# Cross-attention, causal self-attention and a gated expert feed-forward layer

A Trainium2 kernel in raw Bass, and a series of changes to it. Each change is traced through the code, then its result is given.

The kernel runs cross-attention over 16 batches, then causal self-attention over eight batch pairs, then a gated feed-forward layer with eight experts. Each engine has its own instruction stream, and named semaphores carry every dependency between engines. The tensor engine writes matmul results to eight PSUM banks, listed as `bank = scores + outT + maxs + misc`. The vector and scalar engines read these banks into SBUF, and the gpsimd engine works only on SBUF tiles such as `k_heads`. In the self-attention part each pair passes through `attend`, `turn_attention`, `weigh_values`, `turn_output` and `project_output`, with the stages of different pairs interleaved in one loop after `attend(0)`.

## The inputs

The reference program's inputs, by name, type and shape:

~~~text
x: float32 [16, 56, 128]
ctx_1024: float32 [16, 1500, 128]
mask_BxSxS2_bf1: bool [16, 56, 1500]
L0_xattn_Wq: float32 [16, 128, 64]
L0_xattn_Wk: float32 [16, 128, 64]
L0_xattn_Wv: float32 [16, 128, 64]
L0_xattn_Wo: float32 [1024, 128]
L0_ffn_ln1_w: float32 [128]
L0_ffn_ln2_w: float32 [128]
L0_ffn_wq: float32 [128, 128]
L0_ffn_wk: float32 [128, 64]
L0_ffn_wv: float32 [128, 64]
L0_ffn_wo: float32 [128, 128]
L0_ffn_router_w: float32 [128, 8]
L0_ffn_w_gate: float32 [8, 128, 448]
L0_ffn_w_up: float32 [8, 128, 448]
L0_ffn_w_down: float32 [8, 448, 128]
~~~

## The kernel

This version passes the check below. Parts that the changes do not touch are left out, as marked.

~~~python
from contextlib import ExitStack
import concourse.bass as bass
from concourse import mybir
ALU = mybir.AluOpType
ACT = mybir.ActivationFunctionType
AX_X = mybir.AxisListType.X
F32 = mybir.dt.float32
F32R = mybir.dt.float32r
BF16 = mybir.dt.bfloat16
I32 = mybir.dt.int32
U8 = mybir.dt.uint8
B, SQ, D = 16, 56, 128
SK = 1500
H, DH = 16, 64
KT = 125
NT = SK // KT
HALF = H // 2 * SQ
COLS = H * SQ
UNITS = 2 * NT
SUMS = UNITS - 2
KV = 8
SMALL = 12
HA, DA, E, M = 16, 8, 8, 448
MT = 112
NM = M // MT
STEPS = E * 2 * NM
NA, LAG_E = 4, 3
AW = 2 * (2 * DA + 2)
SPLIT_AT = (2, 3, 5)
RMS_EPS = 1e-6
SCALE_A = float(1.0 / DA ** 0.5)
NP = 6
LAG = 3
PAIRS = B // 2
ROW2 = 64
ROWS = ROW2 + SQ
CH = 500
NCH = SK // CH
HP = H // 2
MAXES = HP * NCH
BIG = 2.0 ** 100
SCALE = float(1.0 / SQ ** 0.5)
LN_EPS = 1e-5
SPLIT_V = 512
MAX_COUNT = ((0, 0, 0, 0, 1, 1, 2, 2, 2, 2, 1, 2, 1, 1, 2, 1, 2, 1, 1, 2, 0, 0, 0, 0),
             (0, 0, 0, 0, 0, 1, 2, 1, 2, 2, 1, 2, 1, 2, 2, 1, 2, 1, 2, 2, 0, 0, 0, 0))
MAX_AT = [[range(sum(c[:u]), sum(c[:u + 1])) for u in range(UNITS)] for c in MAX_COUNT]
RSQRT_SEED, NEWTON_STEPS = 0x5F3759DF, 3
GSETS = 6
FOLD_AT, DEN_AT, PROJECT_AT, TURN_AT = (1, 2, 3, 4), 8, (9, 11, 12, 14, 16, 17, 19, 21), 21
TURN_ROWS_AT, QK_AT = 17, (19, 20, 21, 22)
QK_BANKS = (5, 6, 7, 4)
HEADS_FOLD = 4
HEADS_OUT = 2
def xattn_ffn_kernel(nc: bass.Bass, t, out):
    ctx, cross = ExitStack(), ExitStack()
    with ctx:
        def kept(name, shape, dtype=F32):
            return ctx.enter_context(nc.sbuf_tensor(name, shape, dtype))
        def sb(name, shape, dtype=F32):
            return cross.enter_context(nc.sbuf_tensor(name, shape, dtype))
        def sem(name):
            return ctx.enter_context(nc.semaphore(name))
# ... lines 64 to 91 left out
        def by_batch(i):
            return (sb(f"kT_hi{i}", [D, SK], F32R), sb(f"kT_lo{i}", [D, SK], F32R), sb(f"bias_k{i}", [ROW2 + HP, SK], F32R),
                    sb(f"shift{i}", [ROW2 + HP, COLS], F32R), sb(f"q_hi{i}", [D, COLS], F32R),
                    sb(f"q_lo{i}", [D, COLS], F32R), sb(f"v_hi{i}", [KT, NT * D], F32R), sb(f"v_lo{i}", [KT, NT * D], F32R))
# ... lines 96 to 145 left out
        def bank(name):
            return ctx.enter_context(nc.psum_tensor(name, [128, 512], F32))
# ... lines 148 to 174 left out
        s_sum = sem("s_sum")
        s_den, s_inv, s_o = sem("s_den"), sem("s_inv"), sem("s_o")
        s_y, s_y_add = sem("s_y"), sem("s_y_add")
        s_out = sem("s_out")
        s_small, s_mixed = sem("s_small"), sem("s_mixed")
        s_cast, s_twice = sem("s_cast"), sem("s_twice")
        s_zn, s_hT, s_hT_sb = sem("s_zn"), sem("s_hT"), sem("s_hT_sb")
        s_qk, s_rope, s_v, s_v_sb = sem("s_qk"), sem("s_rope"), sem("s_v"), sem("s_v_sb")
        s_kh, s_att, s_att_sub, s_att_exp = sem("s_kh"), sem("s_att"), sem("s_att_sub"), sem("s_att_exp")
        s_attT, s_attT_sb, s_ao, s_ao_sb = sem("s_attT"), sem("s_attT_sb"), sem("s_ao"), sem("s_ao_sb")
        s_aoT, s_aoT_sb, s_wo, s_z = sem("s_aoT"), sem("s_aoT_sb"), sem("s_wo"), sem("s_z")
        s_z2, s_zn2, s_h2, s_h_hi, s_h_lo = sem("s_z2"), sem("s_zn2"), sem("s_h2"), sem("s_h_hi"), sem("s_h_lo")
        s_h2_sb = sem("s_h2_sb")
        s_logits, s_lmax, s_lexp, s_gates = sem("s_logits"), sem("s_lmax"), sem("s_lexp"), sem("s_gates")
        s_gT, s_gT_hi, s_gT_lo = sem("s_gT"), sem("s_gT_hi"), sem("s_gT_lo")
        s_up_raw = [sem(f"s_up_raw{i}") for i in range(2)]
        s_down_raw = [sem(f"s_down_raw{i}") for i in range(2)]
        s_w_hi, s_w_lo = sem("s_w_hi"), sem("s_w_lo")
        s_gc, s_gc_sb = sem("s_gc"), sem("s_gc_sb")
        s_gate, s_up, s_silu, s_upw, s_actf = sem("s_gate"), sem("s_up"), sem("s_silu"), sem("s_upw"), sem("s_actf")
        s_act_hi, s_act_lo, s_down = sem("s_act_hi"), sem("s_act_lo"), sem("s_down")
        s_moe_set = sem("s_moe_set")
        s_moeT, s_moe, s_res, s_final = sem("s_moeT"), sem("s_moe"), sem("s_res"), sem("s_final")
        block = ctx.enter_context(nc.Block())
        @block.sync
        def _(sp):
            sp.wait_ge(s_set, 1)
            for half in range(2):
                sp.dma_start(x_rows[ROW2 * half:ROW2 * half + SQ, :, :],
                             t["x"].rearrange("(t two) q d -> two q t d", two=2)[half]).then_inc(s_x, 16)
            for w, name in ((wq, "wqT"), (wk, "wkT")):
                sp.dma_start(w, t[name]).then_inc(s_wqk, 16)
            for c, name in ((ident, "ident"), (row_sel, "row_sel")):
                sp.dma_start(c[:], t[name]).then_inc(s_const, 16)
            sp.dma_start(pair_sel[ROW2:ROW2 + HP], t["pair_sel"]).then_inc(s_const, 16)
            def load(b):
                sp.dma_start(raw_kT[:], t["ctxT"][b]).then_inc(s_raw_kT, 16)
                for half in range(2):
                    sp.dma_start(raw_mask[SQ * half:SQ * half + SQ], t["mask"][b]).then_inc(s_raw_mask, 16)
                sp.dma_start(raw_v[:], t["ctx"][b]).then_inc(s_raw_v, 16)
            load(0)
            for w, name in ((wv, "wvT"), (wo, "wo")):
                sp.dma_start(w, t[name]).then_inc(s_wvo, 16)
            sp.wait_ge(s_bias_k, NCH)
            for n, w in attn_w.items():
                sp.dma_start(w[:], t[f"attn_{n}"]).then_inc(s_small, 16)
            for c, name in ((router, "router"), (ln_w, "ln_w"), (cos_t, "cos"), (sin_t, "sin"),
                            (head_sel, "head_sel"), (v_sel, "v_sel")):
                sp.dma_start(c[:], t[name]).then_inc(s_small, 16)
            with sp.Fori(1, B) as b:
                sp.wait_ge(s_kT_lo, NCH * b)
                sp.dma_start(raw_kT[:], t["ctxT"][bass.ds(b, 1)].rearrange("o p n -> (o p) n")).then_inc(s_raw_kT, 16)
                sp.wait_ge(s_v_lo, NCH * b)
                sp.dma_start(raw_v[:], t["ctx"][bass.ds(b, 1)].rearrange("o p n -> (o p) n")).then_inc(s_raw_v, 16)
                for half in range(2):
                    sp.dma_start(raw_mask[SQ * half:SQ * half + SQ],
                                 t["mask"][bass.ds(b, 1)].rearrange("o p n -> (o p) n")).then_inc(s_raw_mask, 16)
            sp.wait_ge(s_o, 2 * B - 2)
            for c, name in ((causal_f, "causal"), (rank_tri, "rank_tri"), (expert_sel_f, "expert_sel")):
                sp.dma_start(c[:], t[name]).then_inc(s_mixed, 16)
            for e in range(E):
                if e >= 2:
                    sp.wait_ge(s_w_lo, 3 * (e - 1))
                sp.dma_start(up_raw[e % 2][:], t["w_up"][e]).then_inc(s_up_raw[e % 2], 16)
                sp.dma_start(down_raw[e % 2][:], t["w_down"][e]).then_inc(s_down_raw[e % 2], 16)
            for c in range(2):
                sp.wait_ge(s_final, c + 1)
                for half in range(2):
                    sp.dma_start(out.rearrange("(t two) q d -> two q t d", two=2)[half][:, 4 * c:4 * c + 4],
                                 z[ROW2 * half:ROW2 * half + SQ, 4 * c:4 * c + 4, :]).then_inc(s_out, 16)
            sp.wait_ge(s_out, 64)
        @block.tensor
        def _(pe):
            banks = scores + outT
            def fold_weights(which, g):
                w1, w2, loaded = ((wq, wk, s_wqk), (wv, wo, s_wvo))[which]
                pe.wait_ge(loaded, 32)
                if which:
                    pe.wait_ge(s_folded, g + 1)
                for k in range(HEADS_FOLD):
                    mm = nc.tensor.matmul(banks[g][:, k * D:(k + 1) * D], w1[:, HEADS_FOLD * g + k, :],
                                          w2[:, HEADS_FOLD * g + k, :], start=True, stop=True)
                mm.then_inc(s_fold, 1)
            def fold_queries(pair, g):
                if g == 0:
# ... lines 260 to 262 left out
                for k in range(HEADS_FOLD):
                    mm = nc.tensor.matmul(misc[g % 2][:, k * ROWS:(k + 1) * ROWS], a_w[:, HEADS_FOLD * g + k, :], xq[:],
                                          start=True, stop=True)
                mm.then_inc(s_q, 1)
            def max_scores(b, q, d, first=False):
                c, r = d // HP, d % HP
# ... lines 269 to 278 left out
            def turn_maxima(b):
                pe.wait_ge(s_max_all, b + 1)
                nc.tensor.matmul(misc[0][ROW2:ROW2 + HP, 0:2 * SQ], max_all[:], ident[0:2 * SQ, 0:2 * SQ],
                                 start=True, stop=True).then_inc(s_maxT, 1)
# ... lines 283 to 297 left out
            def weigh(b, q, u, first):
# ... lines 299 to 302 left out
                if j == 0 and not first:
                    pe.wait_ge(s_o, 2 * b - 1 + half)
                pe.wait_ge(s_p_lo, UNITS * b + u + 1)
                nc.tensor.matmul(out_, v_hi[q][:, vs], p_hi[u % NP][:], start=(j == 0), stop=False)
                nc.tensor.matmul(out_, v_hi[q][:, vs], p_lo[u % NP][:], start=False, stop=False)
                nc.tensor.matmul(out_, v_lo[q][:, vs], p_hi[u % NP][:], start=False, stop=(j == NT - 1)) \
                    .then_inc(s_pv, 1)
            def denominators(b, q):
                pe.wait_ge(s_sum, SUMS * (b + 1))
                for h in range(H):
                    mm = nc.tensor.matmul(misc[1][ROW2 * q:ROW2 * q + SQ, h:h + 1], sums[q][:, h * SQ:(h + 1) * SQ],
                                          ones[0:KT, 0:1], start=True, stop=True)
                mm.then_inc(s_den, 1)
            def project(pair, g):
                if g == 1:
                    pe.wait_ge(s_inv, 2 * pair + 2)
                elif g > 1:
                    pe.wait_ge(s_y_add, H * pair + HEADS_OUT * (g - 1))
                for k in range(HEADS_OUT):
                    h = HEADS_OUT * g + k
                    mm = nc.tensor.matmul(misc[g % 2][0:ROWS, k * D:(k + 1) * D], o_pair[:, h, 0:ROWS], b_w[:, h, :],
                                          start=True, stop=True)
                mm.then_inc(s_y, 1)
            def step(b, q, pair=0, first=False, last=False):
                for u in range(UNITS):
                    score(b, q, u, first)
                    if u >= LAG:
                        weigh(b, q, u - LAG, first)
                    elif not first:
                        weigh(b - 1, 1 - q, UNITS - LAG + u, False)
                    if not last:
                        if u in FOLD_AT and q == 1:
                            fold_queries(pair + 1, FOLD_AT.index(u))
                        for d in MAX_AT[q][u]:
                            max_scores(b + 1, 1 - q, d)
                    if u == DEN_AT and not first:
                        denominators(b - 1, 1 - q)
                    if u in PROJECT_AT and q == 0 and not first:
                        project(pair, PROJECT_AT.index(u))
                    if u == TURN_AT and not last:
                        turn_maxima(b + 1)
                    if u == TURN_ROWS_AT and last:
                        turn_rows(0, s_zn, s_hT)
                    if u in QK_AT and last:
                        query_key(0, QK_AT.index(u))
            bank = scores + outT + maxs + misc
            def turn_rows(c, done, sem_):
                for i in range(4 * c, 4 * c + 4):
                    pe.wait_ge(done, i + 1)
                    mm = nc.tensor.transpose(bank[4 + c][:, i % 4 * 128:i % 4 * 128 + 128], zn[:, i, :], ident[:])
                mm.then_inc(sem_, 1)
            def query_key(c, k):
                if k == 0:
                    pe.wait_ge(s_small, 16 * SMALL)
                    pe.wait_ge(s_hT_sb, c + 1)
                if c and k == 1:
                    pe.wait_ge(s_v_sb, 2)
                nc.tensor.matmul(bank[QK_BANKS[k]][:], attn_w[("q", "q_turned", "k", "k_turned")[k]][:],
                                 hT[:, 512 * c:512 * c + 512], start=True, stop=True).then_inc(s_qk, 1)
            for g in range(len(banks)):
                fold_weights(0, g)
            pe.wait_ge(s_const, 48)
            for i in range(PAIRS):
                pe.wait_ge(s_xn, i + 1)
                mm = nc.tensor.transpose(maxs[i // 4][:, (i % 4) * D:(i % 4) * D + D], xn[:, i, :], ident[:])
                if i % 4 == 3:
                    mm.then_inc(s_xT, 1)
            for g in range(2):
                fold_weights(1, g)
            pe.wait_ge(s_folded, len(banks))
# ... lines 373 to 389 left out
            def batch(tile, b):
                return tile[:, ROW2 * b:ROW2 * b + SQ]
            def values(c):
                pe.wait_ge(s_twice, 2 * (c + 1))
                if c:
                    pe.wait_ge(s_rope, 12)
                for b in range(8 * c, 8 * c + 8):
                    mm = nc.tensor.matmul(bank[6 + b // 4 % 2][0:2 * SQ, b % 4 * D:b % 4 * D + D],
                                          hT_twice[:, b, :], attn_w["v"][:], start=True, stop=True)
                    if b % 4 == 3:
                        mm.then_inc(s_v, 1)
            def attend(i):
                if i < 2:
                    pe.wait_ge((s_p, s_o)[i], (UNITS * B, 2 * B)[i])
                    pe.wait_ge(s_cast, 2)
                else:
                    pe.wait_ge(s_att_sub, i - 1)
                for h in range(2):
                    b = 2 * i + h
                    pe.wait_ge(s_kh, b + 1)
                    for c in range(2):
                        o = bank[2 * (i % 2) + c][ROW2 * h:ROW2 * h + SQ, 0:HALF]
                        nc.tensor.matmul(o, batch(qT, b), k_heads[b % 4][:, HP * c:HP * (c + 1), :],
                                         start=True, stop=False)
                        mm = nc.tensor.matmul(o, ident_b[:], causal[:, c * HALF:(c + 1) * HALF], start=False, stop=True)
                mm.then_inc(s_att, 1)
            def turn_attention(i):
                pe.wait_ge(s_att_exp, i + 1)
                if i:
                    pe.wait_ge(s_attT_sb, 2 * i)
                for hp in range(HA // 2):
                    mm = nc.tensor.transpose(bank[4 + hp // 4][0:2 * SQ, hp % 4 * ROWS:hp % 4 * ROWS + ROWS],
                                             att[i % 3][0:ROWS, 2 * hp:2 * hp + 2, :], ident[0:ROWS, 0:ROWS])
                mm.then_inc(s_attT, 1)
            def weigh_values(i):
                pe.wait_ge(s_attT_sb, 2 * (i + 1))
                pe.wait_ge(s_v_sb, 4)
                pe.wait_ge(s_v_ones, 1)
                if i:
                    pe.wait_ge(s_ao_sb, i)
                for hp in range(HA // 2):
                    mm = nc.tensor.matmul(bank[6][0:ROWS, AW * hp:AW * (hp + 1)], attT[i % 2][:, hp, :],
                                          v_heads[:, 2 * i:2 * i + 2, hp, :], start=True, stop=True)
                mm.then_inc(s_ao, 1)
            def turn_output(i):
                pe.wait_ge(s_ao_sb, i + 1)
                if i:
                    pe.wait_ge(s_z, i)
                nc.tensor.transpose(bank[7][:, 0:ROWS], ao[i % 2][0:ROWS, :], ident[0:ROWS, 0:ROWS]).then_inc(s_aoT, 1)
            def project_output(i):
                pe.wait_ge(s_aoT_sb, i + 1)
                nc.tensor.matmul(bank[7][0:ROWS, 128:256], aoT[i % 2][:], attn_w["o"][:], start=True, stop=True) \
                    .then_inc(s_wo, 1)
            pe.wait_ge(s_rope, 6)
            denominators(B - 1, 1)
            pe.wait_ge(s_o, 2 * B)
            for g in range(H // HEADS_OUT):
                if g == 4:
                    attend(0)
                project(PAIRS - 1, g)
            for i in range(PAIRS + 3):
                if i == 1:
                    attend(1)
                    pe.wait_ge(s_y_add, H * PAIRS)
                    values(0)
                    turn_rows(1, s_zn, s_hT)
                    for k in range(4):
                        query_key(1, k)
                    values(1)
                elif 1 < i < PAIRS:
                    attend(i)
                if 3 <= i:
                    turn_output(i - 3)
                if 1 <= i <= PAIRS:
                    turn_attention(i - 1)
                if 3 <= i:
                    project_output(i - 3)
                if 2 <= i <= PAIRS + 1:
                    weigh_values(i - 2)
            for c in range(2):
                turn_rows(c, s_zn2, s_h2)
            for i in range(PAIRS):
                pe.wait_ge(s_h2_sb, i // 4 + 1)
                mm = nc.tensor.matmul(bank[6][0:ROWS, E * i:E * i + E], hT[:, 128 * i:128 * i + ROWS], router[:],
                                      start=True, stop=True)
            mm.then_inc(s_logits, 1)
            def columns(tile, half):
                return tile[:, half * 512:half * 512 + 512].rearrange("p (b n) -> p b n", n=ROW2)[:, :, 0:SQ]
            def spread_gates(e, half):
                pe.wait_ge(s_gT_lo, 2)
                if 2 * e + half >= 1:
                    pe.wait_ge(s_gc_sb, 2 * e + half)
# ... lines 482 to 511 left out
            def turn_back(c):
# ... lines 513 to 515 left out
                for k in range(4):
                    mm = nc.tensor.transpose(bank[7 - c][0:ROWS, D * k:D * (k + 1)],
                                             moeT[:, 128 * (4 * c + k):128 * (4 * c + k) + ROWS], ident[:])
                mm.then_inc(s_moe, 1)
            hidden(0)
            hidden(1)
            pe.wait_ge(s_gates, 1)
            for i in range(PAIRS):
                mm = nc.tensor.transpose(bank[4 + i // 4][0:E, i % 4 * 128:i % 4 * 128 + ROWS], gates[0:ROWS, i, :],
                                         ident[0:ROWS, 0:ROWS])
                if i % 4 == 3:
                    mm.then_inc(s_gT, 1)
            spread_gates(0, 0)
            for n in range(2, STEPS + LAG_E):
# ... lines 530 to 537 left out
        def _(act):
            banks = scores + outT
            def take_weights(which, g):
                act.wait_ge(s_fold, len(banks) * which + g + 1)
                nc.scalar.copy((a_w, b_w)[which][:, HEADS_FOLD * g:HEADS_FOLD * (g + 1), :], banks[g][:]) \
                    .then_inc(s_folded, 1)
            def split_keys(b, q, c):
                if c == 0:
                    act.wait_ge(s_raw_kT, 16 * (b + 1))
                nc.scalar.copy(kT_hi[q][:, c * CH:(c + 1) * CH], raw_kT[:, c * CH:(c + 1) * CH]).then_inc(s_kT_hi, 1)
            def split_values(b, q, c):
                if c == 0:
                    act.wait_ge(s_raw_v, 16 * (b + 1))
                nc.scalar.copy(v_hi[q][:, c * SPLIT_V:(c + 1) * SPLIT_V], raw_v[:, c * SPLIT_V:(c + 1) * SPLIT_V]) \
                    .then_inc(s_v_hi, 1)
            def mask_rows(b, c):
                if c == 0:
                    act.wait_ge(s_raw_mask, 32 * (b + 1))
                nc.scalar.activation(bias_rows[:, c * CH:(c + 1) * CH], raw_mask[:, c * CH:(c + 1) * CH], ACT.Copy,
                                     bias=-BIG, scale=BIG).then_inc(s_bias_rows, 1)
# ... lines 558 to 562 left out
            def take_queries(pair, g):
                act.wait_ge(s_q, 4 * pair + g + 1)
                hs = slice(HEADS_FOLD * SQ * g, HEADS_FOLD * SQ * (g + 1))
                folded = misc[g % 2][:, 0:HEADS_FOLD * ROWS].rearrange("p (h n) -> p h n", h=HEADS_FOLD)
                nc.scalar.copy(q_hi[0][:, hs].rearrange("p (h n) -> p h n", n=SQ), folded[:, :, 0:SQ]).then_inc(s_q_hi, 1)
                nc.scalar.copy(q_next[:, hs].rearrange("p (h n) -> p h n", n=SQ), folded[:, :, ROW2:ROWS]) \
                    .then_inc(s_q_next, 1)
            def take_next_queries(half):
                hs = slice(half * HALF, (half + 1) * HALF)
                nc.scalar.copy(q_hi[1][:, hs], q_next[:, hs]).then_inc(s_q_hi, 1)
            def exponentials(b, u, first):
                act.wait_ge(s_scores, UNITS * b + u + 1)
                nc.scalar.activation(p_hi[u % NP][:], scores[u % 2][0:KT, 0:HALF], ACT.Exp, scale=SCALE)
                if not (first and u < NP):
                    w = (u - NP) % UNITS
                    act.wait_ge(s_sum, SUMS * (b if u >= NP else b - 1) + (w - 1 if w >= 2 else w + 1))
                nc.scalar.activation(p[u % NP][:], scores[u % 2][0:KT, 0:HALF], ACT.Exp, scale=SCALE).then_inc(s_p, 1)
            def take_output(b, q, half):
                act.wait_ge(s_pv, UNITS * b + UNITS - 1 + half)
                nc.scalar.copy(o_pair[:, HP * half:HP * (half + 1), ROW2 * q:ROW2 * q + SQ],
                               outT[half][:, 0:HALF].rearrange("p (h n) -> p h n", h=HP)).then_inc(s_o, 1)
            def step(b, q, pair=0, first=False, last=False):
                n = 1 - q
                for u in range(UNITS):
                    exponentials(b, u, first)
                    if u in (LAG - 2, LAG - 1) and not first:
                        take_output(b - 1, n, u - LAG + 2)
                    if last:
                        continue
                    if u in (0, 5, 7):
                        split_keys(b + 1, n, (0, 5, 7).index(u))
                    if u in (2, 3, 4, 5) and q == 1:
                        take_queries(pair + 1, u - 2)
                    if u in (3, 4) and q == 0:
                        take_next_queries(u - 3)
                    if u in (0, 6, 8):
                        mask_rows(b + 1, (0, 6, 8).index(u))
                    if u in (9, 10, 11):
                        mask_keys(b + 1, n, u - 9)
                    if u in (13, 15, 17):
                        split_values(b + 1, n, (u - 13) // 2)
# ... lines 604 to 628 left out
            def twice(c):
                act.wait_ge(s_hT_sb, c + 1)
                for k in range(2):
                    nc.scalar.copy(hT_twice[:, 8 * c:8 * c + 8, SQ * k:SQ * k + SQ],
                                   hT[:, 512 * c:512 * c + 512].rearrange("p (b n) -> p b n", n=ROW2)[:, :, 0:SQ]) \
                        .then_inc(s_twice, 1)
            twice(0)
            act.wait_ge(s_small, 16 * SMALL)
            nc.scalar.copy(v_heads[:, :, :, 2 * DA:], v_sel[:].rearrange("p (h two d) -> p h two d", two=2, d=DA)[:, :, :, 0]
                           .unsqueeze(1).to_broadcast([2 * SQ, B, HA // 2, 2])).then_inc(s_v_ones, 1)
            act.wait_ge(s_mixed, 48)
            nc.scalar.copy(causal[:], causal_f[:]).then_inc(s_cast, 1)
            nc.scalar.copy(ident_b[:], ident[0:SQ, 0:SQ]).then_inc(s_cast, 1)
            nc.scalar.copy(expert_sel[:], expert_sel_f[:]).then_inc(s_cast, 1)
            def exponentials_a(i):
                act.wait_ge(s_att_sub, i + 1)
                nc.scalar.activation(att[i % 3][0:ROWS], att[i % 3][0:ROWS], ACT.Exp, scale=SCALE_A).then_inc(s_att_exp, 1)
            def take_attT(i):
                act.wait_ge(s_attT, i + 1)
                if i >= 2:
                    act.wait_ge(s_ao, i - 1)
                for c in range(2):
                    nc.scalar.copy(attT[i % 2][:, 4 * c:4 * c + 4, :],
                                   bank[4 + c][0:2 * SQ, 0:4 * ROWS].rearrange("p (h n) -> p h n", h=4)) \
                        .then_inc(s_attT_sb, 1)
            def take_aoT(i):
                act.wait_ge(s_aoT, i + 1)
                if i >= 2:
                    act.wait_ge(s_wo, i - 1)
                nc.scalar.copy(aoT[i % 2][:], bank[7][:, 0:ROWS]).then_inc(s_aoT_sb, 1)
            for i in range(PAIRS + 3):
                if i == 1:
                    twice(1)
                if 3 <= i:
                    take_aoT(i - 3)
                if i < PAIRS:
                    exponentials_a(i)
                if 1 <= i <= PAIRS:
                    take_attT(i - 1)
            def split_expert(e, k):
                act.wait_ge((s_up_raw, s_up_raw, s_down_raw)[k][e % 2], 16 * (e // 2 + 1))
                if e >= 2:
                    act.wait_ge(s_down if k == 2 else s_up, 2 * NM * (e - 1))
                if k < 2:
                    nc.scalar.copy(up_hi[e % 2][:, k, :], up_raw[e % 2][:, k, :]).then_inc(s_w_hi, 1)
                else:
                    nc.scalar.copy(down_hi[e % 2][:], down_raw[e % 2][:]).then_inc(s_w_hi, 1)
            def take_gates(e, half):
                n = 2 * e + half
                act.wait_ge(s_gc, n + 1)
                if n >= 2:
                    act.wait_ge(s_upw, NM * (n - 1))
                nc.scalar.copy(gate_cols[n % 2][:], bank[6][0:MT, 0:HALF]).then_inc(s_gc_sb, 1)
            def silu_of(n):
                act.wait_ge(s_gate, n + 1)
                if n >= NA:
                    act.wait_ge(s_actf, n - NA + 1)
                nc.scalar.activation(silu[n % NA][:], bank[n % 2][0:MT, 0:HALF], ACT.Silu).then_inc(s_silu, 1)
            def high(n):
                act.wait_ge(s_actf, n + 1)
                if n >= NA:
                    act.wait_ge(s_down, n - NA + 1)
                nc.scalar.copy(act_hi[n % NA][:], act_f[n % NA][:]).then_inc(s_act_hi, 1)
            def take_sum(c):
                act.wait_ge(s_moe_set, 1)
# ... lines 694 to 698 left out
            for c in range(2):
                act.wait_ge(s_h2_sb, c + 1)
                nc.scalar.copy(h_hi[:, 512 * c:512 * c + 512], hT[:, 512 * c:512 * c + 512]).then_inc(s_h_hi, 1)
            act.wait_ge(s_lmax, 1)
            nc.scalar.activation(gates[0:ROWS], gates[0:ROWS], ACT.Exp).then_inc(s_lexp, 1)
# ... lines 704 to 722 left out
        def _(dve):
# ... lines 724 to 726 left out
            def then(ins, *more):
                for x in (ins, *more):
                    chained[0] += 1
                    x.then_inc(s_step, 1)
                dve.wait_ge(s_step, chained[0])
            def rsqrt_seed(v, y, a):
                vi, yi, ai = (w.bitcast(I32) for w in (v, y, a))
                then(nc.vector.tensor_scalar(ai, vi, 1, None, ALU.logical_shift_right))
                then(nc.vector.tensor_scalar(yi, ai, -1, RSQRT_SEED, ALU.mult, ALU.add))
            def newton(v, y, a):
                then(nc.vector.scalar_tensor_tensor(out=a, in0=y, scalar=-0.5, in1=y, op0=ALU.mult, op1=ALU.mult))
                then(nc.vector.tensor_tensor(a, a, v, ALU.mult))
                then(nc.vector.scalar_tensor_tensor(out=y, in0=a, scalar=1.5, in1=y, op0=ALU.add, op1=ALU.mult))
            def rsqrt(v, y, a):
                rsqrt_seed(v, y, a)
                for _ in range(NEWTON_STEPS):
                    newton(v, y, a)
            def variances(first, end):
                then(*[nc.vector.bn_aggr(moments[:, i, :], stats[:, i, :]) for i in range(first, end)])
                then(nc.vector.tensor_scalar(nrm[:, 0, first:end], moments[:, first:end, 1], LN_EPS, None, ALU.add))
# ... lines 747 to 771 left out
            def split_next_queries(half):
                hs = slice(half * HALF, (half + 1) * HALF)
                nc.vector.tensor_tensor(q_lo[1][:, hs], q_next[:, hs], q_hi[1][:, hs], ALU.subtract).then_inc(s_q_lo, 1)
# ... lines 775 to 785 left out
            def join_maxima(b):
                dve.wait_ge(s_max_used, MAXES * (b + 1))
                nc.vector.tensor_reduce(max_all[:], max_part[:], AX_X, ALU.max).then_inc(s_max_all, 1)
# ... lines 789 to 796 left out
            def split_probabilities(b, u, first):
                dve.wait_ge(s_p, UNITS * b + u + 1)
                nc.vector.tensor_tensor(p_lo[u % NP][:], p[u % NP][:], p_hi[u % NP][:], ALU.subtract) \
                    .then_inc(s_p_lo, 1)
# ... lines 801 to 805 left out
            def add_heads(pair, g, last=False):
                rows = x_rows[0:ROWS, bass.ds(pair, 1), :].rearrange("p o n -> p (o n)")
                if last:
                    dve.wait_ge(s_y, H // HEADS_OUT * pair + g + 1)
                for k in range(HEADS_OUT):
                    h = HEADS_OUT * g + k
# ... lines 812 to 815 left out
                    ins = nc.vector.scalar_tensor_tensor(
                        out=rows if h == H - 1 else y_rows[0:ROWS, :], in0=misc[g % 2][0:ROWS, k * D:(k + 1) * D],
                        scalar=inv[0:ROWS, h:h + 1], in1=y_rows[0:ROWS, :] if h else rows,
                        op0=ALU.mult, op1=ALU.add)
                    ins.then_inc(s_y_add, 1)
            mean_sq, inv_rms = nrm[:, 2, :], nrm[:, 3, :]
            def layernorm(first, end):
                then(*[nc.vector.tensor_scalar(z[:, i, :], x_rows[:, i, :], moments[:, i, 0:1], nrm[:, 1, i:i + 1],
                                               ALU.subtract, ALU.mult) for i in range(first, end)])
            def squares(first, end):
                for i in range(first, end):
                    nc.vector.tensor_tensor_reduce(out=zn[:, i, :], in0=z[:, i, :], in1=z[:, i, :], scale=1.0,
                                                   scalar=0.0, op0=ALU.mult, op1=ALU.add,
                                                   accum_out=nrm[:, 2, i:i + 1]).then_inc(s_square, 1)
            def mean_squares(first, end):
                then(nc.vector.tensor_scalar(mean_sq[:, first:end], mean_sq[:, first:end], 1.0 / D, RMS_EPS,
                                             ALU.mult, ALU.add))
            def rmsnorm(first, end, sem_):
                for i in range(first, end):
                    nc.vector.tensor_scalar(zn[:, i, :], z[:, i, :], nrm[:, 3, i:i + 1], None, ALU.mult).then_inc(sem_, 1)
            bank = scores + outT + maxs + misc
            def take_turned(which, c, done, sem_):
                dve.wait_ge(done, c + 1)
                nc.vector.tensor_scalar(hT[:, 512 * c:512 * c + 512], bank[4 + c][:], ln_w[:, which:which + 1], None,
                                        ALU.mult).then_inc(sem_, 1)
            def rotate(c, k):
                dst, at = (qT, kT)[k], 6 * c + 3 * k
                dve.wait_ge(s_qk, 4 * c + 2 * k + 2)
                for j, (o, table) in enumerate(((turn_a, cos_t), (turn_b, sin_t))):
                    if at:
                        dve.wait_ge(s_rope, at)
                    nc.vector.tensor_tensor(o[:].rearrange("p (b n) -> p b n", n=ROW2),
                                            bank[QK_BANKS[2 * k + j]][:].rearrange("p (b n) -> p b n", n=ROW2),
                                            table[:].unsqueeze(1).to_broadcast([D, 8, ROW2]), ALU.mult) \
                        .then_inc(s_rope, 1)
                dve.wait_ge(s_rope, at + 2)
                nc.vector.tensor_tensor(dst[:, 512 * c:512 * c + 512], turn_a[:], turn_b[:], ALU.add).then_inc(s_rope, 1)
            def norms_step(u):
                done = PAIRS - 1
# ... lines 855 to 883 left out
            def step(b, q, pair=0, first=False, last=False):
                n = 1 - q
                for u in range(UNITS):
                    if u == 0 and q == 1 and not last:
                        pick_queries(pair + 1)
                    split_probabilities(b, u, first)
                    if MAX_AT[q][u] and not last:
                        dve.wait_ge(s_max, MAXES * (b + 1) + MAX_AT[q][u][-1] + 1)
                        dve.sem_inc(s_max_seen, 1)
                        for d in MAX_AT[q][u]:
                            take_maxima(b + 1, d)
                    if u == TURN_AT + 1 and not last:
                        shift_rows(b + 1, n)
                    if not first:
                        if u == DEN_AT + 1:
                            invert(b - 1, n)
                        if u - 1 in PROJECT_AT and q == 0:
                            add_heads(pair, PROJECT_AT.index(u - 1))
                    if last:
                        norms_step(u)
                        continue
                    if u in (2, 3, 4, 5) and q == 1:
                        split_queries(pair + 1, u - 2)
                    if u in (4, 5) and q == 0:
                        split_next_queries(u - 4)
                    if u == TURN_AT - 1:
                        join_maxima(b + 1)
# ... lines 911 to 952 left out
                       for c in range(2)])
                if i >= 3:
                    dve.wait_ge(s_attT, i - 2)
                for c in range(2):
                    ins = nc.vector.tensor_tensor(
                        att[i % 3][0:ROWS, HP * c:HP * c + HP, :], s_[c],
                        att_max[0:ROWS, i, HP * c:HP * c + HP].unsqueeze(2).to_broadcast([ROWS, HP, SQ]), ALU.subtract)
                ins.then_inc(s_att_sub, 1)
            def take_ao(i):
                dve.wait_ge(s_ao, i + 1)
                if i >= 2:
                    dve.wait_ge(s_aoT, i - 1)
                own = [bank[6][ROW2 * h:ROW2 * h + SQ, 0:AW * HA // 2]
                       .rearrange("p (h b n) -> p h b n", b=2, n=2 * DA + 2)[:, :, h, :] for h in range(2)]
                inv_ = [att_inv[ROW2 * h:ROW2 * h + SQ, i, :].rearrange("p (h two) -> p h two", two=2) for h in range(2)]
                then(*[nc.vector.reciprocal(inv_[h], own[h][:, :, 2 * DA:]) for h in range(2)])
                for h in range(2):
                    ins = nc.vector.tensor_tensor(
                        ao[i % 2][ROW2 * h:ROW2 * h + SQ, :].rearrange("p (h two d) -> p h two d", two=2, d=DA),
                        own[h][:, :, 0:2 * DA].rearrange("p h (two d) -> p h two d", d=DA),
                        inv_[h].unsqueeze(3).to_broadcast([SQ, HA // 2, 2, DA]), ALU.mult)
                ins.then_inc(s_ao_sb, 1)
            def add_attention(i):
                dve.wait_ge(s_wo, i + 1)
                nc.vector.tensor_tensor(z[0:ROWS, i, :], bank[7][0:ROWS, 128:256], z[0:ROWS, i, :], ALU.add) \
                    .then_inc(s_z, 1)
                dve.wait_ge(s_z, i + 1)
                squares(i, i + 1)
            for i in range(PAIRS + 4):
                if 4 <= i:
                    add_attention(i - 4)
                if i < PAIRS:
                    subtract_max(i)
                if i == 0:
                    rotate(1, 0)
                    rotate(1, 1)
                    place_values(1)
# ... lines 990 to 1013 left out
            R = [ROWS, PAIRS, E]
# ... lines 1015 to 1040 left out
            for n in range(STEPS):
# ... lines 1042 to 1053 left out
                if n == 2 * NM:
                    nc.vector.tensor_tensor(z[0:ROWS], z[0:ROWS], x_rows[0:ROWS], ALU.add).then_inc(s_res, 1)
            dve.wait_ge(s_res, 1)
            for c in range(2):
# ... lines 1058 to 1062 left out
        def _(pool):
            for q in range(2):
                nc.gpsimd.memset(bias_k[q][0:ROW2, :].bitcast(F32), 0.0).then_inc(s_gset, 1)
                nc.gpsimd.memset(bias_k[q][ROW2:ROW2 + HP, :].bitcast(F32), 1.0).then_inc(s_gset, 1)
            pool.wait_ge(s_gset, GSETS - 2)
            nc.gpsimd.memset(o_pair[:], 0.0).then_inc(s_gset, 1)
            nc.gpsimd.memset(inv[:], 0.0).then_inc(s_gset, 1)
            def split_values(b, q, c):
                pool.wait_ge(s_v_hi, NCH * b + c + 1)
                cs = slice(c * SPLIT_V, (c + 1) * SPLIT_V)
                nc.gpsimd.tensor_tensor(v_lo[q][:, cs], raw_v[:, cs], v_hi[q][:, cs], ALU.subtract).then_inc(s_v_lo, 1)
            def split_keys(b, q, c):
                pool.wait_ge(s_kT_hi, NCH * b + c + 1)
                nc.gpsimd.tensor_tensor(kT_lo[q][:, c * CH:(c + 1) * CH], raw_kT[:, c * CH:(c + 1) * CH],
                                        kT_hi[q][:, c * CH:(c + 1) * CH], ALU.subtract).then_inc(s_kT_lo, 1)
            def sum_probabilities(b, q, u):
                acc = sums[q][:, u % 2 * HALF:u % 2 * HALF + HALF]
                pool.wait_ge(s_p, UNITS * b + u + 1)
                if u < 4:
                    nc.gpsimd.tensor_tensor(acc, p[u - 2][:], p[u][:], ALU.add).then_inc(s_sum, 1)
                else:
                    pool.wait_ge(s_sum, SUMS * b + u - 3)
                    nc.gpsimd.tensor_tensor(acc, acc, p[u % NP][:], ALU.add).then_inc(s_sum, 1)
            def step(b, q, last=False):
                for u in range(UNITS):
                    if u >= 2:
                        sum_probabilities(b, q, u)
                    if u in (7, 9, 11) and not last:
                        split_keys(b + 1, 1 - q, (u - 7) // 2)
                    if u in (14, 16, 18) and not last:
                        split_values(b + 1, 1 - q, (u - 14) // 2)
            for c in range(NCH):
                split_keys(0, 0, c)
            for c in range(NCH):
                split_values(0, 0, c)
            step(0, 0)
            with pool.Fori(0, PAIRS - 1) as i:
                step(2 * i + 1, 1)
                step(2 * i + 2, 0)
            step(B - 1, 1, last=True)
            for b in range(B):
                if b % 8 == 0:
                    pool.wait_ge(s_rope, 6 * (b // 8 + 1))
                if b >= 4:
                    pool.wait_ge(s_att, (b - 4) // 2 + 1)
                nc.gpsimd.tensor_tensor(k_heads[b % 4][:],
                                        kT[:, ROW2 * b:ROW2 * b + SQ].unsqueeze(1).to_broadcast([D, HA, SQ]),
                                        head_sel[:].unsqueeze(2).to_broadcast([D, HA, SQ]), ALU.mult).then_inc(s_kh, 1)
            pool.wait_ge(s_gates, 1)
            nc.gpsimd.memset(moeT[:], 0.0).then_inc(s_moe_set, 1)
            for n in range(STEPS):
                pool.wait_ge(s_act_hi, n + 1)
                if n >= NA:
                    pool.wait_ge(s_down, n - NA + 1)
                nc.gpsimd.tensor_tensor(act_lo[n % NA][:], act_f[n % NA][:], act_hi[n % NA][:], ALU.subtract) \
                    .then_inc(s_act_lo, 1)
def _constants():
# ... lines 1120 to 1127 left out
    cos = np.tile(np.cos(angle), (1, 2 * HA)).T
    sin = np.tile(np.concatenate([-np.sin(angle), np.sin(angle)], axis=1), (1, HA)).T
# ... lines 1130 to 1134 left out
    return {"cos": cos.astype(np.float32), "sin": sin.astype(np.float32),
            "causal": np.tile(causal, (1, HA)).astype(np.float32), "v_sel": v_sel.reshape(2 * SQ, D),
# ... lines 1137 to 1139 left out
def kernel(x, ctx_1024, mask_BxSxS2_bf1, L0_xattn_Wq, L0_xattn_Wk, L0_xattn_Wv, L0_xattn_Wo, L0_ffn_ln1_w,
# ... lines 1141 to 1171 left out
    t = {n: nc.dram_tensor(f"in_{n}", a.shape, mybir.dt.from_np(a.dtype), kind="ExternalInput").ap()
         for n, a in arrays.items()}
    out = nc.dram_tensor("out", (B, SQ, D), F32, kind="ExternalOutput").ap()
# ... lines 1175 to 1178 left out
~~~

## The check

Each version is built for the chip and then run in the instruction-level simulator with its race detector on. The run must end, and the outputs must be finite and agree with the reference within bounds. A version can fail by a data race (a PSUM bank conflict among them), a semaphore race, a deadlock, NaN or inf, wrong values, a read of memory that it has not written, or a refusal by the build. The simulator fills memory that was never written with NaN and refuses most reads of bytes that still belong to an earlier tile.

## Change 1, to the kernel above

This one passes the check and is taken as given; some later changes start from it.

~~~diff
--- before.py
+++ after.py
@@ -195,6 +195,8 @@
         s_act_hi, s_act_lo, s_down = sem("s_act_hi"), sem("s_act_lo"), sem("s_down")
         s_moe_set = sem("s_moe_set")
         s_moeT, s_moe, s_res, s_final = sem("s_moeT"), sem("s_moe"), sem("s_res"), sem("s_final")
+        def out_banks(i):
+            return (6, 7, 7) if i < PAIRS - 1 else (0, 2, 3)
         block = ctx.enter_context(nc.Block())
         @block.sync
         def _(sp):
@@ -357,7 +359,7 @@
                     pe.wait_ge(s_hT_sb, c + 1)
                 if c and k == 1:
                     pe.wait_ge(s_v_sb, 2)
-                nc.tensor.matmul(bank[QK_BANKS[k]][:], attn_w[("q", "q_turned", "k", "k_turned")[k]][:],
+                nc.tensor.matmul(bank[QK_BANKS[k]][:], attn_w[("k", "k_turned", "q", "q_turned")[k]][:],
                                  hT[:, 512 * c:512 * c + 512], start=True, stop=True).then_inc(s_qk, 1)
             for g in range(len(banks)):
                 fold_weights(0, g)
@@ -401,6 +403,7 @@
             def attend(i):
                 if i < 2:
                     pe.wait_ge((s_p, s_o)[i], (UNITS * B, 2 * B)[i])
+                    pe.wait_ge(s_rope, 6)
                     pe.wait_ge(s_cast, 2)
                 else:
                     pe.wait_ge(s_att_sub, i - 1)
@@ -425,21 +428,22 @@
                 pe.wait_ge(s_attT_sb, 2 * (i + 1))
                 pe.wait_ge(s_v_sb, 4)
                 pe.wait_ge(s_v_ones, 1)
-                if i:
+                if 0 < i < PAIRS - 1:
                     pe.wait_ge(s_ao_sb, i)
                 for hp in range(HA // 2):
-                    mm = nc.tensor.matmul(bank[6][0:ROWS, AW * hp:AW * (hp + 1)], attT[i % 2][:, hp, :],
+                    mm = nc.tensor.matmul(bank[out_banks(i)[0]][0:ROWS, AW * hp:AW * (hp + 1)], attT[i % 2][:, hp, :],
                                           v_heads[:, 2 * i:2 * i + 2, hp, :], start=True, stop=True)
                 mm.then_inc(s_ao, 1)
             def turn_output(i):
                 pe.wait_ge(s_ao_sb, i + 1)
-                if i:
+                if 0 < i < PAIRS - 1:
                     pe.wait_ge(s_z, i)
-                nc.tensor.transpose(bank[7][:, 0:ROWS], ao[i % 2][0:ROWS, :], ident[0:ROWS, 0:ROWS]).then_inc(s_aoT, 1)
+                nc.tensor.transpose(bank[out_banks(i)[1]][:, 0:ROWS], ao[i % 2][0:ROWS, :], ident[0:ROWS, 0:ROWS]) \
+                    .then_inc(s_aoT, 1)
             def project_output(i):
                 pe.wait_ge(s_aoT_sb, i + 1)
-                nc.tensor.matmul(bank[7][0:ROWS, 128:256], aoT[i % 2][:], attn_w["o"][:], start=True, stop=True) \
-                    .then_inc(s_wo, 1)
+                nc.tensor.matmul(bank[out_banks(i)[2]][0:ROWS, 128:256], aoT[i % 2][:], attn_w["o"][:],
+                                 start=True, stop=True).then_inc(s_wo, 1)
             pe.wait_ge(s_rope, 6)
             denominators(B - 1, 1)
             pe.wait_ge(s_o, 2 * B)
@@ -447,7 +451,7 @@
                 if g == 4:
                     attend(0)
                 project(PAIRS - 1, g)
-            for i in range(PAIRS + 3):
+            for i in range(PAIRS + 1):
                 if i == 1:
                     attend(1)
                     pe.wait_ge(s_y_add, H * PAIRS)
@@ -464,8 +468,13 @@
                     turn_attention(i - 1)
                 if 3 <= i:
                     project_output(i - 3)
-                if 2 <= i <= PAIRS + 1:
+                if 2 <= i:
                     weigh_values(i - 2)
+            weigh_values(PAIRS - 1)
+            for i in (PAIRS - 2, PAIRS - 1):
+                turn_output(i)
+            for i in (PAIRS - 2, PAIRS - 1):
+                project_output(i)
             for c in range(2):
                 turn_rows(c, s_zn2, s_h2)
             for i in range(PAIRS):
@@ -655,7 +664,7 @@
                 act.wait_ge(s_aoT, i + 1)
                 if i >= 2:
                     act.wait_ge(s_wo, i - 1)
-                nc.scalar.copy(aoT[i % 2][:], bank[7][:, 0:ROWS]).then_inc(s_aoT_sb, 1)
+                nc.scalar.copy(aoT[i % 2][:], bank[out_banks(i)[1]][:, 0:ROWS]).then_inc(s_aoT_sb, 1)
             for i in range(PAIRS + 3):
                 if i == 1:
                     twice(1)
@@ -839,7 +848,7 @@
                 nc.vector.tensor_scalar(hT[:, 512 * c:512 * c + 512], bank[4 + c][:], ln_w[:, which:which + 1], None,
                                         ALU.mult).then_inc(sem_, 1)
             def rotate(c, k):
-                dst, at = (qT, kT)[k], 6 * c + 3 * k
+                dst, at = (kT, qT)[k], 6 * c + 3 * k
                 dve.wait_ge(s_qk, 4 * c + 2 * k + 2)
                 for j, (o, table) in enumerate(((turn_a, cos_t), (turn_b, sin_t))):
                     if at:
@@ -962,7 +971,7 @@
                 dve.wait_ge(s_ao, i + 1)
                 if i >= 2:
                     dve.wait_ge(s_aoT, i - 1)
-                own = [bank[6][ROW2 * h:ROW2 * h + SQ, 0:AW * HA // 2]
+                own = [bank[out_banks(i)[0]][ROW2 * h:ROW2 * h + SQ, 0:AW * HA // 2]
                        .rearrange("p (h b n) -> p h b n", b=2, n=2 * DA + 2)[:, :, h, :] for h in range(2)]
                 inv_ = [att_inv[ROW2 * h:ROW2 * h + SQ, i, :].rearrange("p (h two) -> p h two", two=2) for h in range(2)]
                 then(*[nc.vector.reciprocal(inv_[h], own[h][:, :, 2 * DA:]) for h in range(2)])
@@ -974,7 +983,7 @@
                 ins.then_inc(s_ao_sb, 1)
             def add_attention(i):
                 dve.wait_ge(s_wo, i + 1)
-                nc.vector.tensor_tensor(z[0:ROWS, i, :], bank[7][0:ROWS, 128:256], z[0:ROWS, i, :], ALU.add) \
+                nc.vector.tensor_tensor(z[0:ROWS, i, :], bank[out_banks(i)[2]][0:ROWS, 128:256], z[0:ROWS, i, :], ALU.add) \
                     .then_inc(s_z, 1)
                 dve.wait_ge(s_z, i + 1)
                 squares(i, i + 1)
@@ -1102,7 +1111,7 @@
             step(B - 1, 1, last=True)
             for b in range(B):
                 if b % 8 == 0:
-                    pool.wait_ge(s_rope, 6 * (b // 8 + 1))
+                    pool.wait_ge(s_rope, 6 * (b // 8) + 3)
                 if b >= 4:
                     pool.wait_ge(s_att, (b - 4) // 2 + 1)
                 nc.gpsimd.tensor_tensor(k_heads[b % 4][:],
~~~

## Change 2, on top of change 1

~~~diff
--- before.py
+++ after.py
@@ -403,7 +403,6 @@
             def attend(i):
                 if i < 2:
                     pe.wait_ge((s_p, s_o)[i], (UNITS * B, 2 * B)[i])
-                    pe.wait_ge(s_rope, 6)
                     pe.wait_ge(s_cast, 2)
                 else:
                     pe.wait_ge(s_att_sub, i - 1)
~~~

The change removes the wait for `s_rope` to reach 6 from the first two calls of `attend`. Two things are to be checked: whether the tensor engine has already waited for the first half of `qT` when `attend(0)` reads it, and whether later calls that read the second half of `qT` are ordered after its rotation, given that `s_kh` can follow from the keys alone.

Each `rotate` call adds three to `s_rope`. `rotate(0, 0)` writes `kT` and `rotate(0, 1)` writes `qT`, so the sixth increment belongs to the add into `qT[:, 0:512]`. `rotate(1, 0)` waits for `s_rope` 6 before its first multiply, so no increment of the second half can stand in for it. In the tensor queue `pe.wait_ge(s_rope, 6)` precedes `denominators(B - 1, 1)`, and `attend(0)` is issued later, inside the `project` loop. The queue has passed the count of 6 by then, and `attend(1)` follows in the same queue.

Pairs 0 to 3 read batches 0 to 7, up to column 64 * 7 + 56 = 504, which is the first half. Pairs 4 to 7 read columns from 512 on. Their `s_kh` counts rest on `pool.wait_ge(s_rope, 6 * (b // 8) + 3)`, which is 9 and, in the second half, covers only `kT`. `values(1)`, however, executes `pe.wait_ge(s_rope, 12)` at trip 1, and `attend(4)` is issued at trip 4. Both halves of `qT` stay ordered.

Verdict: it passes the check.

Result: the version passed the check.

## Change 3, to the kernel above

~~~diff
--- before.py
+++ after.py
@@ -839,7 +839,7 @@
                 nc.vector.tensor_scalar(hT[:, 512 * c:512 * c + 512], bank[4 + c][:], ln_w[:, which:which + 1], None,
                                         ALU.mult).then_inc(sem_, 1)
             def rotate(c, k):
-                dst, at = (qT, kT)[k], 6 * c + 3 * k
+                dst, at = (kT, qT)[k], 6 * c + 3 * k
                 dve.wait_ge(s_qk, 4 * c + 2 * k + 2)
                 for j, (o, table) in enumerate(((turn_a, cos_t), (turn_b, sin_t))):
                     if at:
~~~

The change swaps the destinations in `rotate`, so that its first call for each half writes `kT` and its second writes `qT`. Two things are to be checked: whether the banks that `rotate` reads through `QK_BANKS` hold the projection that belongs to each destination, and whether the `s_rope` counts awaited before `kT` and `qT` are read cover both rotations.

`query_key` is unchanged: with `k` from 0 to 3 it multiplies by `("q", "q_turned", "k", "k_turned")[k]` and writes `bank[QK_BANKS[k]]`, with `QK_BANKS` equal to (5, 6, 7, 4). The query projection is in banks 5 and 6, the key projection in banks 7 and 4. `rotate(c, 0)` reads `QK_BANKS[0]` and `QK_BANKS[1]`, which are banks 5 and 6, and now stores the sum in `kT`. `rotate(c, 1)` reads banks 7 and 4 and stores in `qT`. The rotated queries land in `kT` and the rotated keys in `qT`.

The counts are 3 and 6 for the first half, 9 and 12 for the second. The gpsimd engine waits for `6 * (b // 8 + 1)`, which is 6 or 12, and the tensor engine waits for 6, then for 12 in `values(1)`. Both rotations are covered.

A matmul computes `lhsT.T @ rhs`, so in `attend` entry (i, j) of a head becomes key i times query j, the transposed score. `causal` is added at unchanged positions, so the softmax weighs the wrong scores and the output is wrong.

Verdict: it gives wrong values.

Result: the version gave wrong values.

~~~text
output 0 (16, 56, 128): relative error 1.123e+00 (under 2e-2 is asked for); farthest at (0, 53, 41): 117.24676513671875 for -15.97788143157959
~~~

## Change 4, on top of change 1

~~~diff
--- before.py
+++ after.py
@@ -444,13 +444,6 @@
                 pe.wait_ge(s_aoT_sb, i + 1)
                 nc.tensor.matmul(bank[out_banks(i)[2]][0:ROWS, 128:256], aoT[i % 2][:], attn_w["o"][:],
                                  start=True, stop=True).then_inc(s_wo, 1)
-            pe.wait_ge(s_rope, 6)
-            denominators(B - 1, 1)
-            pe.wait_ge(s_o, 2 * B)
-            for g in range(H // HEADS_OUT):
-                if g == 4:
-                    attend(0)
-                project(PAIRS - 1, g)
             for i in range(PAIRS + 1):
                 if i == 1:
                     attend(1)
~~~

The change deletes the tensor engine's block before the attention loop, which holds two waits, the last `denominators` call, the last pair's `project` calls and `attend(0)`. Two things are to be checked: whether `s_den`, `s_y` and then `s_y_add` still reach every count that is awaited, and whether pair 0's scores are written and counted in `s_att` before `subtract_max(0)` uses them.

In `step`, `denominators` runs for batch `b - 1` when not `first`, which gives `s_den` 15 increments for batches 0 to 14. `project` runs there only for `q == 0 and not first`: the seven even batches 2 to 14, eight groups each, bring `s_y` to 56. Batch 15's denominators and pair 7's `project(PAIRS - 1, g)` stood only in the deleted block.

At trip 1 the tensor queue issues `attend(1)` and then `pe.wait_ge(s_y_add, H * PAIRS)`, which asks for 128. Pairs 0 to 6 give 7 * 16 = 112. The other 16 must come from `add_heads` for pair 7, whose wait under `last` is `s_y` 8 * 7 + g + 1, so 57 to 64. `s_y` stays at 56, and nothing behind the waiting tensor instruction increments it. The tensor engine waits without end.

A second fault is that no `attend(0)` is left, so `attend(1)` makes the first `s_att` increment without pair 0's scores. It cannot reach the output, because `turn_attention(0)` stands behind the `s_y_add` wait that never passes.

Verdict: it deadlocks.

Result: the version deadlocked.

~~~text
DeadlockException: Deadlock detected!
simulate(): machine quiescent with 19 timeline(s) still parked — deadlock:
  core 0 I-109: parked on SemWait { wait: SyncWait { sync_type: semaphore, id: 188, ant_name: Some("s_w_lo"), wait_mode: sem_ge_imm, wait_value: Some(3), wait_reg: None }, receive_overhead_ns: 0 }
  core 0 I-1664: parked on SemWait { wait: SyncWait { sync_type: semaphore, id: 145, ant_name: Some("s_y_add"), wait_mode: sem_ge_imm, wait_value: Some(128), wait_reg: None }, receive_overhead_ns: 12 }
  core 0 I-3682: parked on SemWait { wait: SyncWait { sync_type: semaphore, id: 160, ant_name: Some("s_att_sub"), wait_mode: sem_ge_imm, wait_value: Some(1), wait_reg: None }, receive_overhead_ns: 8 }
[cut]
~~~
